# Edge loads for blocks 1 to 47 taken straight from the input arrays, with a small padded DRAM copy for the last block only

A Trainium2 kernel in raw Bass, reviewed for correctness before it was run.

## The reference

~~~python
import numpy as np
import jax
import jax.numpy as jnp
def _softmax(x, axis=-1):
    return jax.nn.softmax(x, axis=axis)
def _gelu(x):
    return jax.nn.gelu(x, approximate=True)
def _silu(x):
    return jax.nn.silu(x)
def _sigmoid(x):
    return jax.nn.sigmoid(x)
def _layernorm(x, axis=-1, eps=1e-05):
    m = jnp.mean(x, axis=axis, keepdims=True)
    v = jnp.var(x, axis=axis, keepdims=True)
    return (x - m) / jnp.sqrt(v + eps)
def _scatter_add(tgt, idx, src, axis=0):
    return tgt.at[idx].add(src)
def _segment_sum(src, seg, n):
    return jax.ops.segment_sum(src, seg, n)
kernel_name = 'mk_gnn_resnorm_d1_gnn_r8_3a8f78'
def setup_inputs(seed: int=0):
    np.random.seed(seed)
    _w = jnp.asarray
    def _rec_inputs():
        import jax
        import jax.numpy as jnp
        _gk = jax.random.key(seed)
        x = -8.776e-05 + 1 * jax.random.normal(jax.random.fold_in(_gk, 1), (6250, 256), jnp.float32)
        _s = jax.random.randint(jax.random.fold_in(_gk, 2), (100000,), 0, 6250, jnp.int32)
        _d = jax.random.randint(jax.random.fold_in(_gk, 3), (100000,), 0, 6250, jnp.int32)
        _loop = jnp.arange(6250, dtype=jnp.int32)
        src = jnp.concatenate([_s, _d, _loop])
        dst = jnp.concatenate([_d, _s, _loop])
        _o = jnp.argsort(dst, stable=True)
        src = src[_o]
        dst = dst[_o]
        edge_type_16 = jax.random.randint(jax.random.fold_in(_gk, 12), (206250,), 0, 16, jnp.int32)
        edge_weight1 = jax.random.uniform(jax.random.fold_in(_gk, 13), (206250, 1), jnp.float32, 0.0, 0.999998)
        return (x, src, dst, edge_type_16, edge_weight1)
    x, src, dst, edge_type_16, edge_weight1 = _rec_inputs()
    def _L0_gnn_setup():
        import jax, jax.numpy as jnp
        import numpy as np
        N_NODES = 2500
        N_EDGES = 40000
        NUM_RELS = 16
        IN_FEAT = 256
        OUT_FEAT = 256
        key = jax.random.key(seed)
        k_h, k_w, k_n, k_s, k_d, k_r = jax.random.split(key, 6)
        h = jax.random.normal(k_h, (N_NODES, IN_FEAT), dtype=jnp.float32)
        weight = jax.random.normal(k_w, (NUM_RELS, IN_FEAT, OUT_FEAT), dtype=jnp.float32)
        norm = jax.random.uniform(k_n, (N_EDGES, 1), dtype=jnp.float32)
        src = jax.random.randint(k_s, (N_EDGES,), 0, N_NODES, dtype=jnp.int32)
        dst = jax.random.randint(k_d, (N_EDGES,), 0, N_NODES, dtype=jnp.int32)
        rel_type = jax.random.randint(k_r, (N_EDGES,), 0, NUM_RELS, dtype=jnp.int32)
        return {'h': h, 'weight': weight, 'norm': norm, 'src': src, 'dst': dst, 'rel_type': rel_type}
    _L0_gnn_all = _L0_gnn_setup()
    _L0_gnn_in = {k: v for k, v in _L0_gnn_all.items() if k in ('weight',)}
    del _L0_gnn_all
    return {'x': x, 'src': src, 'dst': dst, 'edge_type_16': edge_type_16, 'edge_weight1': edge_weight1, 'L0_gnn_weight': _L0_gnn_in['weight']}
def reference(x, src, dst, edge_type_16, edge_weight1, L0_gnn_weight):
    import jax
    import jax.numpy as jnp
    def _L0_gnn_ref(h, weight, norm, src, dst, rel_type):
        import jax, jax.numpy as jnp
        import numpy as np
        N_NODES = 2500
        N_EDGES = 40000
        NUM_RELS = 16
        IN_FEAT = 256
        OUT_FEAT = 256
        transformed = jnp.einsum('ni,rio->rno', h, weight)
        msg = transformed[rel_type, src] * norm
        out = jax.ops.segment_sum(msg, dst, num_segments=h.shape[0])
        return out
    x = _layernorm(x + _L0_gnn_ref(x, L0_gnn_weight, edge_weight1, src, dst, edge_type_16), axis=-1)
    return x
_drawn_inputs = setup_inputs
def setup_inputs(seed=0):
    import zlib
    import numpy as np
    out = dict(_drawn_inputs(seed))
    spreads = {}
    factors = {}
    for name, (base, spread) in spreads.items():
        noise = np.random.default_rng([zlib.crc32(name.encode()), seed]).standard_normal(out[name].shape)
        drawn = base * np.exp(spread * noise) if base else spread * noise
        out[name] = jnp.asarray(drawn.astype(out[name].dtype))
    for name, factor in factors.items():
        out[name] = (out[name] * factor).astype(out[name].dtype)
    return out
~~~

## The kernel before

This version passed the check below.

Parts that the change does not touch are left out, as marked.

~~~python
from collections import namedtuple
from contextlib import ExitStack
from itertools import count
from math import ceil, sqrt
import concourse.bass as bass
from concourse import mybir
ALU = mybir.AluOpType
ACT = mybir.ActivationFunctionType
AX_X = mybir.AxisListType.X
F32 = mybir.dt.float32
F32R = mybir.dt.float32r
I32 = mybir.dt.int32
P = 128
EPS = 1e-5
SB = 128
UNIT = 1
SPREAD = 3.9
def windows(nodes, edges):
    degree = edges / nodes
    sigma = sqrt(degree)
    tiles = ceil((degree * SB + SPREAD * sigma * sqrt(SB)) / P)
    spans = []
# ... lines 23 to 42 left out
def build(nc, x, src, dst, rel, norm, weight, out):
    N, F = x.shape
    E = src.shape[0]
    R = weight.shape[0]
    KH = F // P
    NB = ceil(N / SB)
    LAST = N - (NB - 1) * SB
    WIN = windows(N, E)
    CT = len(WIN)
    CE = CT * P
    GN = 512 // R
    GROUPS = SB // GN
    OPEN = 2
    RING = 11
    WIDE_FROM, WIDE = 2, 17
    PARTS = ceil(N / GN)
    PT = 10
    BT = GROUPS * PT
    PART_EDGES = PT * P
    SHARED = 6
    DEGREE = E / N
    WMAX = max(end - first for first, end in WIN) * R
    SROW = 330
    SROWS = E // SROW
    SP = 125
    SC = SROWS // SP
    PACK = 125
    BOUNDS = PARTS - GROUPS
    HALF = BOUNDS // 2
    FIRST_AT, TOTAL_AT = 16, 212
    PAD_DST = 1 << 19
    assert CT <= BT and GROUPS % OPEN == 0 and PARTS == GROUPS * NB
    assert SROWS * SROW == E and SP * SC == SROWS and 2 * HALF == BOUNDS <= 192 and E % PACK == 0
    plan = [[Step(t, t, first, end, [(g, max(first, g * GN), min(end, (g + 1) * GN)) for g in range(GROUPS)
                                     if first < (g + 1) * GN and end > g * GN])
             for t, (first, end) in enumerate(WIN)]]
    for b in range(1, NB):
        steps = []
        for s in range(GROUPS):
            part, base = GROUPS * b + s, GN * s
            for j, (first, end) in enumerate(part_windows(DEGREE, min(GN, N - GN * part), PT)):
                if j == 0:
                    steps.append(Step(PT * s, BT + s, base - SHARED, base + end,
                                      ([(part - 1, base - SHARED, base)] if part > GROUPS else []) +
                                      [(part, base, base + end)]))
                    continue
                steps.append(Step(PT * s + j, PT * s + j, base + first, base + end,
                                  [(part, base + first, base + end)]))
        plan.append(steps)
    LAST_TILES = len([1 for step in plan[NB - 1] if step.row >= BT - PT])
# ... lines 93 to 110 left out
    EVAC_LAG = 4
    LOWER_LAG = 9
    SLOTS = 3
    CONVERT, TURN, COPY, KEYS = range(4)
    FIRST_PREPARE = (14, 15, 16, 17)
    SECOND_PREPARE = (1, 2, 4, 6)
    PREPARE = (18, 21, 26, 31)
    AHEAD = 2
    SEEK_ROW, SEEK_GATHER, SEEK_EDGE, SEEK_TURN, SEEK_TABLE, SEEK_COUNTS, SEEK_COPY = 2, 8, 10, 9, 11, 12, 13
    WEIGHTS_AT = {12 + n * 23 // R: n for n in range(R)}
    WEIGHTS_BEFORE = 2
    SURE = 8
    CONFIRM = 3
    PRODUCT_FROM = 8
    NORM_AT = 10
    ENDED_AT, TOTAL_STEP, FLAG_AT = 12, 14, 18
    def products_at(b, t):
        if b == NB - 1:
            return 2 if PRODUCT_FROM <= t < PRODUCT_FROM + KH * R // 2 else 0
        def upto(t):
            return 0 if t < PRODUCT_FROM else ceil(KH * R * (t - PRODUCT_FROM + 1) / (length[b] - PRODUCT_FROM))
        return upto(t) - upto(t - 1)
    DIRECT = 4
    ET = 125
    NT = E // ET
    NR = 125
    NN = N // NR
    assert NT * ET == E and NN * NR == N and KH * P == F and ET <= P
    acc = nc.dram_tensor("acc", [N, F], F32, kind="Internal").ap()
    packed = nc.dram_tensor("packed", [4, E + PART_EDGES], I32, kind="Internal").ap()
    norm_i = norm.rearrange("e a -> (e a)").bitcast(I32)
    with ExitStack() as ctx:
        def sb(name, shape, dt=F32):
            return ctx.enter_context(nc.sbuf_tensor(name, shape, dt))
        fast = ExitStack()
        def sbf(name, shape, dt=F32):
            return fast.enter_context(nc.sbuf_tensor(name, shape, dt))
        def sem(name):
            return ctx.enter_context(nc.semaphore(name))
        ident = sb("ident", [P, P])
        earlier = sb("earlier", [P, P])
        rel_iota = sb("rel_iota", [P, R])
        eps_col = sb("eps_col", [P, 1])
        ones = sb("ones", [P, 1])
        bound_col = sb("bound_col", [P, 2])
        sample_i = sb("sample_i", [P, SC], I32)
        sample = sb("sample", [P, SC])
        below = sb("below", [P, SC, BOUNDS])
        hit_row = sb("hit_row", [P, 2])
        hit_row_i = sb("hit_row_i", [P, 2], I32)
        hit_cnt = sb("hit_cnt", [P, 2])
        first_edge = sb("first_edge", [P, 2])
        first_i = sb("first_i", [1, BOUNDS], I32)
        tiles_row = sb("tiles_row", [1, BOUNDS])
        tiles_i = sb("tiles_i", [1, BOUNDS], I32)
        tiles_of = sb("tiles_of", [P, BOUNDS])
        ones_row = sb("ones_row", [1, P])
        pad_i = sb("pad_i", [64, 2, PART_EDGES // 64], I32)
        raw = sb("raw", [BT, 4, P], I32)
        raw_f = sb("raw_f", [BT, 3, P])
        meta = sb("meta", [P, SLOTS, 4, BT])
        idx = sb("idx", [P, SLOTS, BT], I32)
        key_a = sb("key_a", [P, BT])
        key_all = sb("key_all", [P, BT])
        key = sb("key", [P, SLOTS, BT + GROUPS])
        key_in = sb("key_in", [P, BT + GROUPS])
        key_hit = sb("key_hit", [P, BT + GROUPS])
        tile_no = sb("tile_no", [P, PT])
        hits = sb("hits", [P, 1])
        total = sb("total", [P, 1])
# ... lines 181 to 220 left out
        g_to = sb("g_to", [P, 1])
        g_toi = sb("g_toi", [P, 1], I32)
        n_stat = sb("n_stat", [P, 6])
        n_mv = sb("n_mv", [P, 2])
        n_std = sb("n_std", [P, 1])
        n_rstd = sb("n_rstd", [P, 1])
        n_out = sb("n_out", [P, F])
        ps_a = ctx.enter_context(nc.psum_tensor("ps_a", [P, OPEN, KH, GN * R], F32))
        ps_m = ctx.enter_context(nc.psum_tensor("ps_m", [P, 512], F32))
        ps_i = ctx.enter_context(nc.psum_tensor("ps_i", [P, 512], F32))
        ps_z = ctx.enter_context(nc.psum_tensor("ps_z", [P, 2, 512], F32))
        spare = rows[:, CT:BT, :].rearrange("p t f -> p (t f)")
        hit_dst = spare[:, 0:2 * SROW].bitcast(I32).rearrange("p (q e) -> p q e", q=2)
        bound_row, first_tile, first_near = (spare[:, n:n + BOUNDS]
                                             for n in range(2 * SROW, 2 * SROW + 3 * BOUNDS, BOUNDS))
        over_below = below.rearrange("p c b -> p (c b)")
        over_w_raw = w_raw.rearrange("p a k n -> p (a k n)")
        fit = SC * BOUNDS // WMAX
        assert WIDE - RING <= fit + 2 * KH * F // WMAX
        def spread_at(n):
            later = slot_of[n] - RING
            if later < 0:
                return spread[:, slot_of[n], :]
            if later < fit:
                return over_below[:, later * WMAX:later * WMAX + WMAX]
            return over_w_raw[:, (later - fit) * WMAX:(later - fit) * WMAX + WMAX]
        hit_cmp = z_rows.rearrange("p n f -> p (n f)")[:, 0:2 * SROW].rearrange("p (q e) -> p q e", q=2)
        ps_f = ps_m[:, 256:512]
        iota = ps_i[:, 0:WMAX]
# ... lines 250 to 264 left out
        sums_made = sem("sums_made")
        rows_updated = sem("rows_updated")
        rows_stored = sem("rows_stored")
        general_steps = sem("general_steps")
        norm_rows_in = sem("norm_rows_in")
        norm_deviation_made = sem("norm_deviation_made")
        norm_variance_made = sem("norm_variance_made")
        norm_rows_made = sem("norm_rows_made")
        norm_rows_stored = sem("norm_rows_stored")
        tile_ended = sem("tile_ended")
        ticks = sem("ticks")
        samples_in = sem("samples_in")
        edges_packed = sem("edges_packed")
        padding_made = sem("padding_made")
        samples_compared = sem("samples_compared")
        samples_counted = sem("samples_counted")
        hit_row_made = sem("hit_row_made")
        hit_row_in = sem("hit_row_in")
        first_edge_made = sem("first_edge_made")
        first_edge_turned = sem("first_edge_turned")
        first_edges_ready = sem("first_edges_ready")
        tile_counts_made = sem("tile_counts_made")
        tile_counts_ready = sem("tile_counts_ready")
        tile_counts_spread = sem("tile_counts_spread")
        tile_counts_copied = sem("tile_counts_copied")
        edges_in = sem("edges_in")
        direct_idx_in = sem("direct_idx_in")
        edges_converted = sem("edges_converted")
# ... lines 293 to 323 left out
        G = slice(0, ET)
        def wait(eng, s, b, per, more):
            if b * per + more > 0:
                eng.wait_ge(s, b * per + more)
# ... lines 328 to 355 left out
            for row in own_tiles(b):
                upto[b, row] = so_far.get(pair(row), 0)
        def arrives(b, row):
            return late_in[row // PT] if is_late(b, row) else rows_in[pair(row)]
        def arrival(b, row):
            if is_late(b, row):
                return late_in[row // PT], 16 if row == CT - 1 else 32
            return rows_in[pair(row)], upto[b, row]
        def fast_sync(sp):
            def load_edges(b):
                for s in range(GROUPS):
                    n = GROUPS * (b - 1) + s
                    first = sp.value_load(first_i[0:1, n:n + 1], min_val=0, max_val=E)
                    sp.dma_start(raw[PT * s:PT * s + PT, :, :],
                                 packed[:, bass.ds(first, PART_EDGES)].rearrange("a (j p) -> j a p", p=P)).then_inc(
                                     edges_in, 16)
            def raw_left(b):
                sp.wait_ge(edges_converted, b)
                sp.wait_ge(edges_turned, b)
            def load_weights(n):
                if n >= 2:
                    sp.wait_ge(w_lower_made, n - 1)
                sp.dma_start(w_raw[:, n % 2, :, :], weight[n, :, :].rearrange("(k p) n -> p k n", p=P)).then_inc(
                    weights_in[n % 2], 16)
            sp.dma_start(direct_idx[:, :], src[0:DIRECT * P].rearrange("(j p) -> p j", p=P),
                         allow_slow_non_contiguous=True).then_inc(direct_idx_in, 16)
            for a, v in enumerate((src, dst, rel, norm_i)):
                sp.dma_start(raw[0:CT, a, :], v[0:CE].rearrange("(j p) -> j p", p=P)).then_inc(edges_in, 16)
            sp.dma_start(sample_i[0:SP, :], dst.rearrange("(p c e) -> p c e", c=SC, e=SROW)[:, :, 0],
                         allow_slow_non_contiguous=True).then_inc(samples_in, 16)
            sp.dma_start(xr[:, :], x[0:SB, :]).then_inc(own_rows_in, 16)
            for n in range(WEIGHTS_BEFORE):
                load_weights(n)
            sp.wait_ge(first_edges_ready, 1)
            sp.wait_ge(edges_packed, 8 * 16)
            raw_left(1)
            load_edges(1)
            for n in range(WEIGHTS_BEFORE, R):
                load_weights(n)
            raw_left(2)
            load_edges(2)
            raw_left(3)
            load_edges(3)
            for b in range(1, NB):
                if b + 3 < NB:
                    raw_left(b + 3)
                    load_edges(b + 3)
                sp.wait_ge(rows_normalised, b)
                rows_of = min(SB, N - b * SB)
                sp.dma_start(out[(b - 1) * SB:b * SB, :], z_out[:, :]).then_inc(rows_out, 16)
                sp.dma_start(xr[0:rows_of, :], x[b * SB:b * SB + rows_of, :]).then_inc(own_rows_in, 16)
            sp.wait_ge(rows_normalised, NB)
            EVEN = LAST // 16 * 16
            sp.dma_start(out[(NB - 1) * SB:N - LAST + EVEN, :], z_out[0:EVEN, :]).then_inc(rows_out, 16)
            sp.dma_start(out[N - LAST + EVEN:N, :], z_out[EVEN:LAST, :]).then_inc(rows_out, 16)
            flag = uncounted(sp)
            sp.wait_ge(rows_out, (NB + 1) * 16)
            return flag
        def fast_pool(pool):
            pool.memset(ident[:, :], 0.0).then_inc(constants_made, 1)
            pool.iota(bound_row[:, :], [[GN, BOUNDS]], base=SB, channel_multiplier=0,
                      allow_small_or_imprecise_dtypes=True).then_inc(constants_made, 1)
            pool.iota(bound_col[:, :], [[GN * HALF, 2]], base=SB, channel_multiplier=GN,
# ... lines 419 to 422 left out
            pool.iota(tile_no[:, :], [[1, PT]], base=0, channel_multiplier=0,
                      allow_small_or_imprecise_dtypes=True).then_inc(constants_made, 1)
            pool.memset(pad_i[:, 0, :], 0).then_inc(padding_made, 1)
            pool.memset(pad_i[:, 1, :], PAD_DST).then_inc(padding_made, 1)
            pool.iota(block_base[:, :], [[SB * R, NB + 1]], base=0, channel_multiplier=0,
                      allow_small_or_imprecise_dtypes=True).then_inc(constants_made, 1)
            pool.iota(col_iota[:, :], [[1, WMAX]], base=1, channel_multiplier=0,
                      allow_small_or_imprecise_dtypes=True).then_inc(constants_made, 1)
            for width, t0, t1 in runs([(step.end - step.first) * R for step in plan[0]]):
                pool.memset(first_width[:, t0:t1], float(width)).then_inc(window_widths_made, 1)
            gathered = [pool.alloc_register(f"gathered{s}") for s in range(GROUPS)]
            def gather(b, row, arrived):
                index = direct_idx[:, row:row + 1] if b == 0 and row < DIRECT else idx[:, b % SLOTS, row:row + 1]
                pool.indirect_dma_start(rows[:, row, :], None, x,
                                        bass.IndirectOffsetOnAxis(ap=index, axis=0)).then_inc(arrived, 16)
            def confirm(s):
                pool.wait_ge(late_in[s], gathered[s])
                pool.sem_inc(optional_rows_in, 1)
            def buffer_left(b, row):
                used = [row_done[b - 1, r] for r in ([row, row + 1] if row % PT == SURE else [row]) if (b - 1, r) in row_done]
                if used:
                    pool.wait_ge(tiles_summed, signals(max(used)))
            def gather_first():
                pool.wait_ge(direct_idx_in, 16)
                for t in range(CT):
                    if t == DIRECT:
                        pool.wait_ge(keys_made, 1)
                    if t == SEEK_GATHER:
                        pool.wait_ge(hit_row_made, 1)
                        for q in range(2):
                            pool.indirect_dma_start(hit_dst[0:HALF, q, :], None, dst.rearrange("(r e) -> r e", e=SROW),
                                                    bass.IndirectOffsetOnAxis(ap=hit_row_i[0:HALF, q:q + 1], axis=0),
                                                    bounds_check=SROWS - 1, oob_is_err=False).then_inc(hit_row_in, 16)
                    gather(0, t, arrives(0, t))
                for s in range(GROUPS):
# ... lines 458 to 481 left out
        def fast_vector(dve):
            seek_step = count(1)
            key_step = count(1)
            def done(ins):
                ins.then_inc(seek_steps, 1)
                dve.wait_ge(seek_steps, next(seek_step))
# ... lines 488 to 493 left out
            B = slice(0, HALF)
            def seek_row():
                dve.wait_ge(samples_counted, 1)
                done(dve.tensor_scalar(hit_row[B, :], ps_f[B, 0:2], -1.0, 0.0, ALU.add, ALU.max))
                dve.tensor_copy(hit_row_i[B, :], hit_row[B, :]).then_inc(hit_row_made, 1)
            def seek_edge():
                dve.wait_ge(hit_row_in, 32)
                for q in range(2):
                    done(dve.tensor_scalar(hit_cmp[B, q, :], hit_dst[B, q, :], bound_col[B, q:q + 1], None, ALU.is_lt))
                    done(dve.reduce_sum(hit_cnt[B, q:q + 1], hit_cmp[B, q, :], axis=AX_X))
                dve.scalar_tensor_tensor(out=first_edge[B, :], in0=hit_row[B, :], scalar=float(SROW),
                                         in1=hit_cnt[B, :], op0=ALU.mult, op1=ALU.add).then_inc(first_edge_made, 1)
            def seek_table():
                dve.wait_ge(first_edge_turned, 2)
                done(dve.tensor_scalar(first_near[0:1, :], ps_f[0:1, FIRST_AT:FIRST_AT + BOUNDS], 1.0 / P,
                                       (1.0 - P) / (2 * P), ALU.mult, ALU.add))
                done(dve.tensor_scalar(first_tile[0:1, :], first_near[0:1, :], float(1 << 23), None, ALU.add))
                done(dve.tensor_scalar(first_near[0:1, :], first_tile[0:1, :], float(-(1 << 23)), None, ALU.add))
                dve.tensor_scalar(first_i[0:1, :], first_near[0:1, :], float(P), None, ALU.mult).then_inc(
                    first_edges_ready, 1)
                done(dve.tensor_tensor(tiles_row[0:1, 0:BOUNDS - 1], first_near[0:1, 1:BOUNDS],
                                       first_near[0:1, 0:BOUNDS - 1], ALU.subtract))
                done(dve.memset(tiles_row[0:1, BOUNDS - 1:BOUNDS], float(LAST_TILES)))
                dve.sem_inc(tile_counts_made, 1)
                dve.tensor_copy(tiles_i[0:1, :], tiles_row[0:1, :]).then_inc(tile_counts_ready, 1)
            def seek_copy():
                later = sorted({step.column: ((step.first * R - 1), (step.end - step.first) * R) for step in plan[2]}.items()
                               | {PT * s: (0, 0) for s in range(GROUPS)}.items())
                for column, (first, width) in later:
                    dve.memset(win_base[:, column:column + 1], float(first)).then_inc(window_bases_made, 1)
                    dve.memset(win_width[:, column:column + 1], float(width)).then_inc(window_bases_made, 1)
                dve.wait_ge(window_bases_made, len(first_runs) + 3 + 2 * len(later))
                dve.wait_ge(tile_counts_spread, 1)
                dve.tensor_copy(tiles_of[:, :], ps_f[:, FIRST_AT:FIRST_AT + BOUNDS]).then_inc(tile_counts_copied, 1)
            def key_done(ins):
                ins.then_inc(key_steps, 1)
                dve.wait_ge(key_steps, next(key_step))
            def count_keys(upto, width, k):
# ... lines 532 to 534 left out
                key_done(dve.reduce_sum(hits[:, :], key_hit[:, 0:upto], axis=AX_X))
                dve.tensor_tensor(total[:, :], total[:, :], hits[:, :], ALU.add).then_inc(blocks_counted, 1)
            def first_keys():
                dve.wait_ge(edges_copied, 1)
# ... lines 539 to 570 left out
            def normalise(b):
                wait(dve, products_made, b, 1, -1)
                wait(dve, own_rows_in, b, 16, -16)
                dve.tensor_tensor(z_own[:, :], xr[:, :], ps_z[:, b % 2, 0:F], ALU.add).then_inc(upper_added, 1)
                wait(dve, upper_added, b, 1, -1)
                dve.tensor_tensor(z[:, :], z_own[:, :], ps_z[:, b % 2, F:2 * F], ALU.add).then_inc(residual_added, 1)
                wait(dve, residual_added, b, 1, -1)
                dve.bn_stats(z_stat[:, :], z[:, :]).then_inc(variance_steps, 1)
                wait(dve, variance_steps, b, 2, -3)
                dve.bn_aggr(z_mv[:, :], z_stat[:, :]).then_inc(variance_steps, 1)
                wait(dve, deviation_made, b, 1, -1)
                dve.reciprocal(z_rstd[:, :], z_std[:, :]).then_inc(rstd_made, 1)
                wait(dve, rstd_made, b, 1, -1)
                wait(dve, rows_out, b, 16, -32)
                dve.tensor_scalar(z_out[:, :], z[:, :], z_mv[:, 0:1], z_rstd[:, :],
                                  ALU.subtract, ALU.mult).then_inc(rows_normalised, 1)
            def lower_part(part):
                b, g = part // GROUPS, part % GROUPS
                for h in range(KH):
# ... lines 590 to 592 left out
                    dve.tensor_tensor(a_lo[:, b % 2, h, :, at_g],
                                      ps_a[:, g % OPEN, h, 0:nodes * R].rearrange("p (n r) -> p r n", r=R),
                                      a_hi[:, b % 2, h, :, at_g].bitcast(F32), ALU.subtract).then_inc(
                                          a_lower_made, 1)
            def tile_block(b, sums, products, rows_):
                for t in range(length[b]):
                    n = start_of[b] + t
                    if b == NB - 2 and t == ENDED_AT:
                        dve.wait_ge(blocks_counted, NB)
                        dve.sem_inc(count_ended, 1)
                    if b == NB - 2 and t == FLAG_AT:
                        dve.wait_ge(flag_steps, 1)
                        dve.tensor_scalar(flag_f[:, :], ps_f[0:1, TOTAL_AT:TOTAL_AT + 1], float(E), None,
                                          ALU.not_equal).then_inc(flag_steps, 1)
                        dve.wait_ge(flag_steps, 2)
                        dve.tensor_copy(flag_i[:, :], flag_f[:, :]).then_inc(flag_steps, 1)
                    if sums:
                        if b == 0 and t in WEIGHTS_AT:
                            w = WEIGHTS_AT[t]
                            dve.wait_ge(w_upper_made, w + 1)
                            dve.tensor_tensor(w_parts[:, w, :, 1, :], w_raw[:, w % 2, :, :],
                                              w_parts[:, w, :, 0, :].bitcast(F32), ALU.subtract).then_inc(w_lower_made, 1)
                        for ahead in prepared(b, t, KEYS):
                            keys(ahead)
# ... lines 617 to 622 left out
                        dve.tensor_scalar(spread_at(n)[:, 0:width], iota[:, 0:width],
                                          key[:, b % SLOTS, step.column:step.column + 1],
                                          meta[:, b % SLOTS, 3, step.row:step.row + 1],
                                          ALU.is_equal, ALU.mult).then_inc(spreads_made, 1)
                    for part in evacuated_at.get(n - LOWER_LAG, ()):
                        lower_part(part)
# ... lines 629 to 631 left out
            for base, t0, t1 in first_runs:
                dve.memset(first_base[:, t0:t1], float(base - 1)).then_inc(window_bases_made, 1)
            dve.memset(spare[:, 2 * SROW + BOUNDS:], 0.0).then_inc(window_bases_made, 1)
            dve.memset(total[:, :], 0.0).then_inc(window_bases_made, 1)
            dve.memset(ones_row[:, :], 1.0).then_inc(window_bases_made, 1)
            dve.memset(ones[:, :], 1.0).then_inc(columns_made, 1)
            dve.memset(eps_col[:, :], EPS).then_inc(columns_made, 1)
            dve.wait_ge(window_bases_made, len(first_runs) + 3)
            dve.wait_ge(window_widths_made, len(runs([step.end - step.first for step in plan[0]])))
            dve.wait_ge(constants_made, 6)
            dve.tensor_copy(iota, col_iota[:, :]).then_inc(columns_made, 1)
            first_keys()
            dve.wait_ge(columns_made, 3)
            seek_samples()
            seek = {SEEK_ROW: seek_row, SEEK_EDGE: seek_edge, SEEK_TABLE: seek_table, SEEK_COPY: seek_copy}
            blocks(dve, tile_block)
        def runs(values):
            starts = [n for n, v in enumerate(values) if n == 0 or v != values[n - 1]]
            return [(values[n], n, m) for n, m in zip(starts, starts[1:] + [len(values)])]
        def fast_scalar(act):
            def convert_edges(b):
                wait(act, edges_in, b, 64, 64)
                wait(act, edges_turned, b, 1, 0)
                C = columns(b)
                act.activation(raw_f[0:C, :, :], raw[0:C, 0:3, :], ACT.Copy).then_inc(edges_converted, 1)
            def copy_edges(b):
                k, C = b % SLOTS, columns(b)
                wait(act, edges_turned, b, 1, 1)
                if b >= SLOTS:
                    act.wait_ge(spreads_made, start_of[b - SLOTS + 1])
                act.activation(meta[:, k, :, 0:C], ps_m[:, 0:4 * C].rearrange("p (a t) -> p a t", a=4),
                               ACT.Copy).then_inc(edges_copied, 1)
            def pack_edges():
                for a, v in enumerate((src, dst, rel, norm_i)):
                    act.dma_start(packed[a, 0:E].rearrange("(p e) -> p e", p=PACK),
                                  v.rearrange("(p e) -> p e", p=PACK)).then_inc(edges_packed, 16)
                act.wait_ge(padding_made, 2)
                for a in range(4):
                    act.dma_start(packed[a, E:E + PART_EDGES].rearrange("(p e) -> p e", p=64),
                                  pad_i[:, int(a == 1), :]).then_inc(edges_packed, 16)
            def evacuate(part):
                b, g = part // GROUPS, part % GROUPS
                act.wait_ge(tiles_summed, signals(closes[part]))
                if g == 0:
                    wait(act, products_made, b, 1, -1)
                nodes = min(GN, N - GN * part)
                for h in range(KH):
                    act.activation(a_hi[:, b % 2, h, :, g * GN:g * GN + nodes],
                                   ps_a[:, g % OPEN, h, 0:nodes * R].rearrange("p (n r) -> p r n", r=R),
                                   ACT.Copy).then_inc(a_upper_made, 1)
            def tile_block(b, sums, products, rows_):
                for t in range(length[b]):
                    if sums:
                        if b == 0 and t in WEIGHTS_AT:
                            n = WEIGHTS_AT[t]
                            act.wait_ge(weights_in[n % 2], 16 * (n // 2 + 1))
                            act.activation(w_parts[:, n, :, 0, :], w_raw[:, n % 2, :, :], ACT.Copy).then_inc(
                                w_upper_made, 1)
                        for ahead in prepared(b, t, CONVERT):
                            convert_edges(ahead)
                        for ahead in prepared(b, t, COPY):
                            copy_edges(ahead)
                    for part in evacuated_at.get(start_of[b] + t - EVAC_LAG, ()):
                        evacuate(part)
                    if rows_ and t == NORM_AT:
                        if b == 2:
                            act.wait_ge(columns_made, 2)
                        wait(act, variance_steps, b, 2, -2)
                        act.activation(z_std[:, :], z_mv[:, 1:2], ACT.Sqrt, bias=eps_col[:, :]).then_inc(
                            deviation_made, 1)
            convert_edges(0)
            copy_edges(0)
            pack_edges()
            blocks(act, tile_block)
        def fast_tensor(pe):
            def seek_count():
                pe.wait_ge(columns_made, 2)
                pe.wait_ge(edges_copied, 1)
                pe.wait_ge(samples_compared, SC)
                for q in range(2):
                    for c in range(SC):
                        ins = pe.matmul(ps_f[0:HALF, q:q + 1], below[0:SP, c, q * HALF:(q + 1) * HALF],
                                        ones[0:SP, :], start=c == 0, stop=c == SC - 1)
                ins.then_inc(samples_counted, 1)
            def seek_turn():
                pe.wait_ge(first_edge_made, 1)
                for q in range(2):
                    at_q = FIRST_AT + q * HALF
                    pe.transpose(ps_f[0:1, at_q:at_q + HALF], first_edge[0:HALF, q:q + 1],
                                 ident[0:HALF, 0:HALF]).then_inc(first_edge_turned, 1)
            def seek_counts():
                pe.wait_ge(tile_counts_made, 1)
                pe.matmul(ps_f[:, FIRST_AT:FIRST_AT + BOUNDS], ones_row[0:1, :], tiles_row[0:1, :],
                          start=True, stop=True).then_inc(tile_counts_spread, 1)
            def turn_edges(b):
                wait(pe, edges_converted, b, 1, 1)
                wait(pe, edges_copied, b, 1, 0)
                if b == 1:
                    pe.wait_ge(tile_counts_copied, 1)
                C = columns(b)
# ... lines 732 to 735 left out
            def product(b, n):
                r, h = n // KH, n % KH
                if n == 0:
                    if b == 1:
                        pe.wait_ge(w_lower_made, R)
                    wait(pe, a_lower_made, b, GROUPS * KH, 0)
                    wait(pe, residual_added, b, 1, -2)
                zk, ak = ps_z[:, (b + 1) % 2, :], (b + 1) % 2
                pe.matmul(zk, a_hi[:, ak, h, r, :], w_parts[:, r, h, :, :].rearrange("p a f -> p (a f)"),
# ... lines 745 to 749 left out
            def tile_block(b, sums, products, rows_):
                done, arrived = 0, set()
                for t in range(length[b]):
                    if sums:
# ... lines 754 to 765 left out
                        if step.row not in arrived:
# ... lines 767 to 771 left out
                            elif step.row % PT == SURE:
                                pe.wait_ge(optional_rows_in, GROUPS * (b - 1) + step.row // PT + 1)
                        for h in range(KH):
                            for part, begin, stop in step.parts:
# ... lines 776 to 799 left out
        def general_sync(sp):
# ... lines 801 to 805 left out
            with sp.Fori(0, NT) as i:
                sp.wait_ge(tile_ended, i + 1)
                sp.sem_inc(ticks, 1)
                at = bass.ds(i * ET, ET)
                sp.dma_start(g_src[G, :], src[at].rearrange("(p a) -> p a", a=1)).then_inc(tile_edges_in, 16)
                sp.dma_start(g_dst[G, :], dst[at].rearrange("(p a) -> p a", a=1)).then_inc(tile_edges_in, 16)
                sp.dma_start(g_rel[G, :], rel[at].rearrange("(p a) -> p a", a=1)).then_inc(tile_edges_in, 16)
                sp.dma_start(g_norm[G, :], norm[at, :]).then_inc(tile_edges_in, 16)
            sp.wait_ge(tile_ended, NT + 1)
            with sp.Fori(0, NN) as t:
                sp.dma_start(g_rows[0:NR, :], acc[bass.ds(t * NR, NR), :]).then_inc(norm_rows_in, 16)
                sp.wait_ge(norm_rows_made, t + 1)
                sp.sem_inc(ticks, 1)
                sp.dma_start(out[bass.ds(t * NR, NR), :], n_out[0:NR, :]).then_inc(norm_rows_stored, 16)
                sp.wait_ge(norm_rows_stored, t * 16 + 16)
                sp.sem_inc(ticks, 1)
# ... lines 822 to 845 left out
        def general_vector(dve):
            dve.wait_ge(constants_made, 9)
            with dve.Fori(0, NT) as i:
                c = i * 11
                def done(ins):
                    ins.then_inc(general_steps, 1)
                dve.wait_ge(tile_edges_in, i * 64 + 64)
# ... lines 853 to 870 left out
                for r in range(R):
                    dve.wait_ge(relation_multiplied, i * R + r + 1)
                    if r == 0:
                        dve.tensor_scalar(g_y[G, :], ps_r[G, r % 2, 0:F], g_mask[G, r:r + 1], None,
                                          ALU.mult).then_inc(relation_added, 1)
                    else:
                        dve.wait_ge(relation_added, i * R + r)
                        dve.scalar_tensor_tensor(out=g_y[G, :], in0=ps_r[G, r % 2, 0:F], scalar=g_mask[G, r:r + 1],
                                                 in1=g_y[G, :], op0=ALU.mult, op1=ALU.add).then_inc(relation_added, 1)
                dve.wait_ge(sums_made, i + 1)
                dve.wait_ge(dst_rows_in, i * 16 + 16)
# ... lines 882 to 884 left out
            L = slice(0, NR)
            with dve.Fori(0, NN) as t:
# ... lines 887 to 897 left out
                dve.tensor_scalar(n_out[L, :], g_rows[L, :], n_mv[L, 0:1], n_rstd[L, :],
                                  ALU.subtract, ALU.mult).then_inc(general_steps, 1)
                dve.wait_ge(general_steps, c + 4)
                dve.sem_inc(norm_rows_made, 1)
        def general_scalar(act):
            with act.Fori(0, NT) as i:
                act.wait_ge(messages_turned, i * 3 + 2)
                act.activation(g_msgT[:, :, 0:ET], ps_t[:, :, 0:ET], ACT.Copy).then_inc(messages_copied, 1)
            with act.Fori(0, NN) as t:
                act.wait_ge(norm_variance_made, t + 1)
                act.activation(n_std[0:NR, :], n_mv[0:NR, 1:2], ACT.Sqrt, bias=eps_col[0:NR, :]).then_inc(
                    norm_deviation_made, 1)
        def general_tensor(pe):
# ... lines 911 to 942 left out
        @block.scalar
        def _(act):
            fast_scalar(act)
            with act.If(uncounted(act) == 1):
# ... lines 947 to 952 left out
_INS = ["x", "src", "dst", "edge_type_16", "edge_weight1", "L0_gnn_weight"]
def kernel(**inputs):
# ... lines 955 to 959 left out
    for name in _INS:
        a = np.ascontiguousarray(inputs[name])
        arrays[f"in_{name}"] = a
        args.append(nc.dram_tensor(f"in_{name}", a.shape, mybir.dt.from_np(a.dtype), kind="ExternalInput").ap())
    out = nc.dram_tensor("out", inputs["x"].shape, F32, kind="ExternalOutput").ap()
# ... lines 965 to 967 left out
~~~

## The change

The earlier version copied all four edge arrays into one padded DRAM tensor before any block after block 0 could load its edges. This version loads each part's 1280 edges directly from `src`, `dst`, `rel` and `norm_i`. Only the last block, whose reads may run past the end, uses a short padded copy called `ending`. Start offsets are clamped to the legal range, and any clamp that changes an offset is added to `total`, so the existing count check selects the general path.

~~~diff
--- before.py
+++ after.py
@@ -65,15 +65,17 @@
     SROW = 330
     SROWS = E // SROW
     SP = 125
     SC = SROWS // SP
-    PACK = 125
     BOUNDS = PARTS - GROUPS
     HALF = BOUNDS // 2
     FIRST_AT, TOTAL_AT = 16, 212
     PAD_DST = 1 << 19
+    TAIL = E % P + 63 * P
+    ENDING = E - TAIL
+    LAST_FIRST = (E - PART_EDGES) // P * P
     assert CT <= BT and GROUPS % OPEN == 0 and PARTS == GROUPS * NB
-    assert SROWS * SROW == E and SP * SC == SROWS and 2 * HALF == BOUNDS <= 192 and E % PACK == 0
+    assert SROWS * SROW == E and SP * SC == SROWS and 2 * HALF == BOUNDS <= 192
     plan = [[Step(t, t, first, end, [(g, max(first, g * GN), min(end, (g + 1) * GN)) for g in range(GROUPS)
                                      if first < (g + 1) * GN and end > g * GN])
              for t, (first, end) in enumerate(WIN)]]
     for b in range(1, NB):
@@ -136,9 +138,9 @@
     NR = 125
     NN = N // NR
     assert NT * ET == E and NN * NR == N and KH * P == F and ET <= P
     acc = nc.dram_tensor("acc", [N, F], F32, kind="Internal").ap()
-    packed = nc.dram_tensor("packed", [4, E + PART_EDGES], I32, kind="Internal").ap()
+    ending = nc.dram_tensor("ending", [4, TAIL + PART_EDGES], I32, kind="Internal").ap()
     norm_i = norm.rearrange("e a -> (e a)").bitcast(I32)
     with ExitStack() as ctx:
         def sb(name, shape, dt=F32):
             return ctx.enter_context(nc.sbuf_tensor(name, shape, dt))
@@ -160,8 +162,9 @@
         hit_row_i = sb("hit_row_i", [P, 2], I32)
         hit_cnt = sb("hit_cnt", [P, 2])
         first_edge = sb("first_edge", [P, 2])
         first_i = sb("first_i", [1, BOUNDS], I32)
+        cut = sb("cut", [1, 1])
         tiles_row = sb("tiles_row", [1, BOUNDS])
         tiles_i = sb("tiles_i", [1, BOUNDS], I32)
         tiles_of = sb("tiles_of", [P, BOUNDS])
         ones_row = sb("ones_row", [1, P])
@@ -232,8 +235,9 @@
         spare = rows[:, CT:BT, :].rearrange("p t f -> p (t f)")
         hit_dst = spare[:, 0:2 * SROW].bitcast(I32).rearrange("p (q e) -> p q e", q=2)
         bound_row, first_tile, first_near = (spare[:, n:n + BOUNDS]
                                              for n in range(2 * SROW, 2 * SROW + 3 * BOUNDS, BOUNDS))
+        first_cut = first_tile
         over_below = below.rearrange("p c b -> p (c b)")
         over_w_raw = w_raw.rearrange("p a k n -> p (a k n)")
         fit = SC * BOUNDS // WMAX
         assert WIDE - RING <= fit + 2 * KH * F // WMAX
@@ -273,9 +277,9 @@
         norm_rows_stored = sem("norm_rows_stored")
         tile_ended = sem("tile_ended")
         ticks = sem("ticks")
         samples_in = sem("samples_in")
-        edges_packed = sem("edges_packed")
+        ending_filled = sem("ending_filled")
         padding_made = sem("padding_made")
         samples_compared = sem("samples_compared")
         samples_counted = sem("samples_counted")
         hit_row_made = sem("hit_row_made")
@@ -364,12 +368,19 @@
         def fast_sync(sp):
             def load_edges(b):
                 for s in range(GROUPS):
                     n = GROUPS * (b - 1) + s
-                    first = sp.value_load(first_i[0:1, n:n + 1], min_val=0, max_val=E)
-                    sp.dma_start(raw[PT * s:PT * s + PT, :, :],
-                                 packed[:, bass.ds(first, PART_EDGES)].rearrange("a (j p) -> j a p", p=P)).then_inc(
-                                     edges_in, 16)
+                    if b == NB - 1:
+                        first = sp.value_load(first_i[0:1, n:n + 1], min_val=0, max_val=TAIL)
+                        sp.dma_start(raw[PT * s:PT * s + PT, :, :],
+                                     ending[:, bass.ds(first, PART_EDGES)].rearrange(
+                                         "a (j p) -> j a p", p=P)).then_inc(edges_in, 64)
+                    else:
+                        first = sp.value_load(first_i[0:1, n:n + 1], min_val=0, max_val=LAST_FIRST)
+                        for a, v in enumerate((src, dst, rel, norm_i)):
+                            sp.dma_start(raw[PT * s:PT * s + PT, a, :],
+                                         v[bass.ds(first, PART_EDGES)].rearrange("(j p) -> j p", p=P)).then_inc(
+                                             edges_in, 16)
             def raw_left(b):
                 sp.wait_ge(edges_converted, b)
                 sp.wait_ge(edges_turned, b)
             def load_weights(n):
@@ -386,9 +397,8 @@
             sp.dma_start(xr[:, :], x[0:SB, :]).then_inc(own_rows_in, 16)
             for n in range(WEIGHTS_BEFORE):
                 load_weights(n)
             sp.wait_ge(first_edges_ready, 1)
-            sp.wait_ge(edges_packed, 8 * 16)
             raw_left(1)
             load_edges(1)
             for n in range(WEIGHTS_BEFORE, R):
                 load_weights(n)
@@ -397,8 +407,10 @@
             raw_left(3)
             load_edges(3)
             for b in range(1, NB):
                 if b + 3 < NB:
+                    if b + 3 == NB - 1:
+                        sp.wait_ge(ending_filled, 8 * 16)
                     raw_left(b + 3)
                     load_edges(b + 3)
                 sp.wait_ge(rows_normalised, b)
                 rows_of = min(SB, N - b * SB)
@@ -508,10 +520,19 @@
                 done(dve.tensor_scalar(first_near[0:1, :], ps_f[0:1, FIRST_AT:FIRST_AT + BOUNDS], 1.0 / P,
                                        (1.0 - P) / (2 * P), ALU.mult, ALU.add))
                 done(dve.tensor_scalar(first_tile[0:1, :], first_near[0:1, :], float(1 << 23), None, ALU.add))
                 done(dve.tensor_scalar(first_near[0:1, :], first_tile[0:1, :], float(-(1 << 23)), None, ALU.add))
-                dve.tensor_scalar(first_i[0:1, :], first_near[0:1, :], float(P), None, ALU.mult).then_inc(
-                    first_edges_ready, 1)
+                EARLY, LATE = slice(0, BOUNDS - GROUPS), slice(BOUNDS - GROUPS, BOUNDS)
+                done(dve.tensor_scalar(first_cut[0:1, EARLY], first_near[0:1, EARLY], float(LAST_FIRST // P), None,
+                                       ALU.min))
+                done(dve.tensor_scalar(first_cut[0:1, LATE], first_near[0:1, LATE], float(ENDING // P), None, ALU.max))
+                done(dve.tensor_scalar(first_i[0:1, EARLY], first_cut[0:1, EARLY], float(P), None, ALU.mult))
+                dve.tensor_scalar(first_i[0:1, LATE], first_cut[0:1, LATE], float(P), float(ENDING), ALU.mult,
+                                  ALU.subtract).then_inc(first_edges_ready, 1)
+                done(dve.tensor_tensor(first_cut[0:1, :], first_cut[0:1, :], first_near[0:1, :], ALU.not_equal))
+                done(dve.reduce_sum(cut[0:1, :], first_cut[0:1, :], axis=AX_X))
+                done(dve.scalar_tensor_tensor(out=total[0:1, :], in0=cut[0:1, :], scalar=float(1 << 20),
+                                              in1=total[0:1, :], op0=ALU.mult, op1=ALU.add))
                 done(dve.tensor_tensor(tiles_row[0:1, 0:BOUNDS - 1], first_near[0:1, 1:BOUNDS],
                                        first_near[0:1, 0:BOUNDS - 1], ALU.subtract))
                 done(dve.memset(tiles_row[0:1, BOUNDS - 1:BOUNDS], float(LAST_TILES)))
                 dve.sem_inc(tile_counts_made, 1)
@@ -649,9 +670,9 @@
             starts = [n for n, v in enumerate(values) if n == 0 or v != values[n - 1]]
             return [(values[n], n, m) for n, m in zip(starts, starts[1:] + [len(values)])]
         def fast_scalar(act):
             def convert_edges(b):
-                wait(act, edges_in, b, 64, 64)
+                act.wait_ge(edges_in, 64 + 256 * b)
                 wait(act, edges_turned, b, 1, 0)
                 C = columns(b)
                 act.activation(raw_f[0:C, :, :], raw[0:C, 0:3, :], ACT.Copy).then_inc(edges_converted, 1)
             def copy_edges(b):
@@ -660,16 +681,16 @@
                 if b >= SLOTS:
                     act.wait_ge(spreads_made, start_of[b - SLOTS + 1])
                 act.activation(meta[:, k, :, 0:C], ps_m[:, 0:4 * C].rearrange("p (a t) -> p a t", a=4),
                                ACT.Copy).then_inc(edges_copied, 1)
-            def pack_edges():
+            def fill_ending():
                 for a, v in enumerate((src, dst, rel, norm_i)):
-                    act.dma_start(packed[a, 0:E].rearrange("(p e) -> p e", p=PACK),
-                                  v.rearrange("(p e) -> p e", p=PACK)).then_inc(edges_packed, 16)
+                    act.dma_start(ending[a, 0:TAIL].rearrange("(p e) -> p e", p=6),
+                                  v[ENDING:E].rearrange("(p e) -> p e", p=6)).then_inc(ending_filled, 16)
                 act.wait_ge(padding_made, 2)
                 for a in range(4):
-                    act.dma_start(packed[a, E:E + PART_EDGES].rearrange("(p e) -> p e", p=64),
-                                  pad_i[:, int(a == 1), :]).then_inc(edges_packed, 16)
+                    act.dma_start(ending[a, TAIL:TAIL + PART_EDGES].rearrange("(p e) -> p e", p=64),
+                                  pad_i[:, int(a == 1), :]).then_inc(ending_filled, 16)
             def evacuate(part):
                 b, g = part // GROUPS, part % GROUPS
                 act.wait_ge(tiles_summed, signals(closes[part]))
                 if g == 0:
@@ -700,9 +721,9 @@
                         act.activation(z_std[:, :], z_mv[:, 1:2], ACT.Sqrt, bias=eps_col[:, :]).then_inc(
                             deviation_made, 1)
             convert_edges(0)
             copy_edges(0)
-            pack_edges()
+            fill_ending()
             blocks(act, tile_block)
         def fast_tensor(pe):
             def seek_count():
                 pe.wait_ge(columns_made, 2)
~~~

## The check

The check is the build for the chip, then a run in the instruction-level simulator with its race detector on. The run must end, and the outputs must be finite and agree with the reference within bounds. The ways it can end:

A. it passes
B. a data race: two accesses to the same memory (SBUF, PSUM or DRAM) that nothing orders, a PSUM bank conflict among them
C. a semaphore race: a wait that different increments can meet, or an increment or clear that is not ordered with a wait and can change what the wait sees
D. deadlock or hang: instructions wait on each other for ever, whether the build finds the cycle, the simulator stops, or the run times out
E. NaN or inf turns up in an output or on the way
F. wrong values: finite, but they differ from the reference by more than the check allows
G. a read of memory that was never written or still holds another tile's data, or an access out of bounds
H. the build refuses the kernel: no space, an operand or instruction that the hardware rules do not allow, or a check of the builder such as low-precision accumulation
I. the chip stops the program with an error

## The review, before the run

**Constants.** E = 206250, so E % 128 = 42.
- TAIL = 42 + 63·128 = 8106, ENDING = 198144 = 1548·128, and LAST_FIRST = 1601·128 = 204928.
- 8106 = 6·1351, so `rearrange("(p e) -> p e", p=6)` divides evenly.
- NB = 49, BOUNDS = 192 and GROUPS = 4. Block 48 uses n = 188..191, which is exactly `LATE`.

**Bounds.** Early reads end at or before 204928 + 1280 = 206208, which is below E. For late reads, `first_near` is at most 1611, giving offset 8064. That is below `max_val=TAIL`, and the read ends at 9344 inside 9386. Index TAIL in `ending` corresponds to edge E, so padding begins where it did in `packed`.

**Does a clamp fire on this data?** The last early bound is node 6112, with about 138·33 = 4554 edges after it. Its tile is about 1575, below 1601. Node 6144 starts near edge 202750, tile about 1584, above 1548. Random spread is under one tile, so `cut` is 0 and `total` is unchanged. `tiles_row` still uses the unclamped `first_near`.

**`edges_in` counts.** Block 0 adds 64. Blocks 1 to 47 add 4·4·16 = 256 each. Block 48 adds 4·64 = 256. `act.wait_ge(edges_in, 64 + 256 * b)` therefore needs every increment up to block b. Block b+1 cannot add early, because `raw_left(b+1)` waits for `edges_converted` and `edges_turned` to reach b+1.

The 64-step completion increment is new. The Trainium skill's page "DMA: Bandwidth & Descriptors" allows a larger multiple of 16, with the sequencer adding the excess. That early excess is harmless because the wait needs the full sum. The final wait value is 12352, against 3136 before; the general path already writes waits far larger.

**`raw`.** Sixteen DMAs write disjoint `[10, 128]` pieces covering all 40 rows and four arrays. ACT reads after the full count and PE follows `edges_converted`. Reuse is held by `raw_left`.

**`ending`.** ACT issues eight DMAs of 16. SP waits `ending_filled` for 128 at b = 45, just before `load_edges(48)`, its only reader. Pad writes still follow `padding_made`. Other blocks read only inputs, so dropping the `edges_packed` wait is safe.

**`first_i`.** The early half is waited through `done`. The late half carries `first_edges_ready`, so SP's wait covers both. `mult` by 128 then `subtract` of ENDING is exact in fp32.

**`first_cut`.** It aliases `first_tile`, whose last read was waited on. EARLY and LATE together rewrite all 192 columns. One spot has no wait: the late `first_i` op reads `first_cut[LATE]`, then `tensor_tensor(first_cut[0:1, :], ...)` overwrites it. This is a write after a read on one in-order engine. The Trainium skill's page "VectorE: DVE Perf Modes" says the next op does not start until the pipe empties and warns only about reads after writes. A very strict detector could still object.

All these uses of `spare` precede `tile_counts_made` and `tile_counts_ready` in DVE order, so they do not widen its lifetime past the old last read of `first_near`.

**`total`.** The new add reads what block 0's count may have written. Later DVE ops have been waited through `seek_steps`, and the engine completes in order. The add is itself waited before block 1's count at t = 17 or later. PE reads `total` only near the end, after `count_ended`.

**Space and operands.** `cut` adds one fp32 per partition in an SBUF that looks tightly packed. All new DVE operands start at partition 0. `min`, `max` and `not_equal` write fp32. Slicing 1-D inputs with `bass.ds` already appears in the general path.

**Deadlock.** SP loses one wait and gains one on DMAs issued long before. ACT's order is unchanged.

**Least trust:** the unwaited overwrite of `first_cut` after the late `first_i` read, then the increment of 64.

Chances: A 77%, B 7%, C 3%, D 3%, E 1%, F 2%, G 1%, H 5%, I 1%.

Forecast: A

## The result

The version failed with a data race.

~~~text
RaceCondition: Single-core race (core 0)
WRITE(rows) without proper synchronization with prior op READ(rows) which is DVE instruction #79, but this WRITE is only synchronized with DVE instructions through #78.
Prior Instruction I-15092 : DVE TensorScalarPtr wait:S[seek_steps]>=12 out=[dt.int32@first_i_set+188:[[192, 1], [1, 4]]] in=[dt.float32@rows_set+10000:[[10240, 1], [1, 4]], 128, 198144] op0=AluOpType.mult reverse0=False op1=AluOpType.subtract reverse1=False apply_transpose=False is_tensor_scalar_addr=False is_scalar_tensor_tensor=False is_tensor_tensor_scan=False negate_second_output=False  update:S[first_edges_ready]++1
Current Instruction I-15093 : DVE TensorTensor out=[dt.float32@rows_set+9812:[[10240, 1], [1, 192]]] in=[dt.float32@rows_set+9812:[[10240, 1], [1, 192]], dt.float32@rows_set+10004:[[10240, 1], [1, 192]]] op=AluOpType.not_equal  update:S[seek_steps]++1
~~~

## The repair

A later version passed the same check. Against the failing version:

~~~diff
--- before.py
+++ after.py
@@ -522,18 +522,19 @@
                 done(dve.tensor_scalar(first_tile[0:1, :], first_near[0:1, :], float(1 << 23), None, ALU.add))
                 done(dve.tensor_scalar(first_near[0:1, :], first_tile[0:1, :], float(-(1 << 23)), None, ALU.add))
                 EARLY, LATE = slice(0, BOUNDS - GROUPS), slice(BOUNDS - GROUPS, BOUNDS)
                 done(dve.tensor_scalar(first_cut[0:1, EARLY], first_near[0:1, EARLY], float(LAST_FIRST // P), None,
                                        ALU.min))
                 done(dve.tensor_scalar(first_cut[0:1, LATE], first_near[0:1, LATE], float(ENDING // P), None, ALU.max))
                 done(dve.tensor_scalar(first_i[0:1, EARLY], first_cut[0:1, EARLY], float(P), None, ALU.mult))
                 dve.tensor_scalar(first_i[0:1, LATE], first_cut[0:1, LATE], float(P), float(ENDING), ALU.mult,
                                   ALU.subtract).then_inc(first_edges_ready, 1)
+                dve.wait_ge(first_edges_ready, 1)
                 done(dve.tensor_tensor(first_cut[0:1, :], first_cut[0:1, :], first_near[0:1, :], ALU.not_equal))
                 done(dve.reduce_sum(cut[0:1, :], first_cut[0:1, :], axis=AX_X))
                 done(dve.scalar_tensor_tensor(out=total[0:1, :], in0=cut[0:1, :], scalar=float(1 << 20),
                                               in1=total[0:1, :], op0=ALU.mult, op1=ALU.add))
                 done(dve.tensor_tensor(tiles_row[0:1, 0:BOUNDS - 1], first_near[0:1, 1:BOUNDS],
                                        first_near[0:1, 0:BOUNDS - 1], ALU.subtract))
                 done(dve.memset(tiles_row[0:1, BOUNDS - 1:BOUNDS], float(LAST_TILES)))
                 dve.sem_inc(tile_counts_made, 1)
                 dve.tensor_copy(tiles_i[0:1, :], tiles_row[0:1, :]).then_inc(tile_counts_ready, 1)
~~~

## Why

**The lines.** In `seek_table` the change splits the old single write of `first_i` into an early and a late half, both reading the old `first_tile` row under the new name `first_cut`. The late half is:

`dve.tensor_scalar(first_i[0:1, LATE], first_cut[0:1, LATE], float(P), float(ENDING), ALU.mult, ALU.subtract).then_inc(first_edges_ready, 1)`

The next DVE instruction overwrites that row in place:

`done(dve.tensor_tensor(first_cut[0:1, :], first_cut[0:1, :], first_near[0:1, :], ALU.not_equal))`

`done` adds an increment and then makes DVE wait for it. The late half is not wrapped in `done`. Its only increment goes to `first_edges_ready`, and the sole wait on that semaphore in the printed code is SP's `sp.wait_ge(first_edges_ready, 1)`. No DVE wait for that late read stands between the two instructions.

**Matching the message.** The view `first_cut = first_tile` lies in `rows`. BOUNDS is 192 and GROUPS is 4, so `LATE` is columns 188 to 191.
- The current instruction writes 192 elements from `rows_set+9812`, which is all of `first_cut`. Its second input at 10004 = 9812 + 192 is `first_near`.
- The prior instruction reads four elements from 10000 = 9812 + 188 and writes four at `first_i_set+188`. Its immediates are 128 and 198144, which are P and ENDING. It is the late half.

So the overlap is columns 188 to 191, written after being read.

**What was ordered.** The prior instruction carries `wait:S[seek_steps]>=12`, the wait that `done` put after the early half. That covers DVE "through #78". The late half is #79. The current instruction carries no wait and updates only `seek_steps`, after its own write. Being next in the same queue does not count as ordering for the detector.

**Why the old code was clean.** There the op that incremented `first_edges_ready` read `first_near`. The op after it wrote `tiles_row` and only read `first_near`. These two DVE reads of `first_near` need no order, so leaving that op without `done` was sound. The change kept the pattern but put a write of the op's input directly behind it.

**The repair.** The one added line is `dve.wait_ge(first_edges_ready, 1)`, placed between the two instructions. The late half is the only increment of that semaphore in the printed code, so the value 1 means that this very instruction has completed, its read included. SP's wait for the same value is a threshold and is not disturbed. This adds the missing order, so it cures the hazard and does not merely quiet the report. No other line differs between the failing and the passing version.

It follows that the rest of the change passes this check as written: the completion increments of 64, the waits `64 + 256 * b`, the use of `ending`, the clamps, the add into `total` and the SBUF space for `cut`. Writing the comparison into a separate row would also remove the conflict (not run).

**Not settled.** The printed `done` calls before the late half count to eleven: one in `seek_row`, four in `seek_edge`, six in `seek_table`. The twelfth must lie in lines left out. This does not affect the explanation.

## On a chip

Harm on a chip is not shown and looks unlikely here, since the late op reads four elements and the next op reaches column 188 only after 188 others, in the same in-order queue. The Trainium skill's VectorE page measures stale data only for a read after a write between two unwaited ops of one engine. It gives no measurement for a write after a read between two ops, so this rests on the code and on inference.

## The review in hindsight

The review named the exact pair: "the late `first_i` op reads `first_cut[LATE]`, then `tensor_tensor(first_cut[0:1, :], ...)` overwrites it". It called this the least trusted place, yet gave B 7% and forecast A.

The step that went wrong was setting it aside with "This is a write after a read on one in-order engine" and the page's remark that the next op waits for the pipe to empty. Two things were assumed. One was that a chip-timing argument would probably satisfy the race detector, although the review added that a very strict one could object. The other was that the remark holds without exception. The same page says that a next op that is not held starts earlier, and both ops here start in the same quadrant, so its model does not hold the second.

The code gave a warning before any run. `done` follows nearly every DVE step here, and `normalise` waits on DVE's own `upper_added`, `residual_added` and `rstd_made`. Those waits show that queue order alone was not relied on there. An op without a self-wait followed by an op that writes its input was the first of the review's two open suspicions, and no line of code closed it. The repaired run contradicts none of the review's reasoning on `edges_in`, `ending`, the clamps and `total`. It does not show whether a clamp fired, since a fired clamp selects the general path and need not fail the check.

## What to carry to other kernels

When a change inserts an instruction after one whose only increment is meant for another engine, check whether the new instruction writes anything that the earlier one reads or writes, or reads anything that it writes. Program order on one VectorE queue did not satisfy the race detector for a write after a read; the repair that passed made the engine wait on a semaphore that the reader itself increments. Reusing a scratch row in place is one way such a gap opens, because an op that formerly shared only reads with its successor can now conflict with it.
